# A change to a kernel

A Trainium2 kernel in raw Bass. Each change is traced through the code before it is run; then its result is given, and at the end why.

## The inputs

From the reference program:

~~~python
kernel_name = 'mk_macaron_d2_jaxref_r4_87f14c'
~~~

The reference program's inputs, by name, type and shape:

~~~text
L0_attn_x: float32 [4, 1024, 256]
L0_attn_W_qkv: float32 [768, 256]
L0_attn_W_o: float32 [256, 256]
L0_ffn_W_router: float32 [256, 4]
L0_ffn_W1: float32 [4, 256, 1024]
L0_ffn_b1: float32 [4, 1024]
L0_ffn_Wo: float32 [1024, 256]
L0_ffn_bo: float32 [256]
L0_ffn_ln_gamma: float32 [256]
L0_ffn_ln_beta: float32 [256]
L1_attn_Wqkv: float32 [256, 768]
L1_attn_bqkv: float32 [768]
L1_attn_gamma_q: float32 [256]
L1_attn_beta_q: float32 [256]
L1_attn_gamma_k: float32 [256]
L1_attn_beta_k: float32 [256]
L1_attn_Wo: float32 [256, 256]
L1_attn_bo: float32 [256]
L1_ffn_w_gate: float32 [704, 256]
L1_ffn_w_up: float32 [704, 256]
L1_ffn_w_down: float32 [256, 704]
~~~

## The kernel

This version passes the check below. Parts that the changes do not touch are left out, as marked.

~~~python
from contextlib import ExitStack
import concourse.bass as bass
from concourse import mybir
F32 = mybir.dt.float32
BF16 = mybir.dt.bfloat16
I32 = mybir.dt.int32
U32 = mybir.dt.uint32
ALU = mybir.AluOpType
ACT = mybir.ActivationFunctionType
AX = mybir.AxisListType
P = 128
BATCH, SEQ, D = 4, 1024, 256
TOKENS = BATCH * SEQ
TILES = TOKENS // P
BT = SEQ // P
KD = D // P
HEADS, HD = 16, 16
# ... lines 18 to 25 left out
BLOCK = 16
LN_EPS = 1e-5
# ... lines 28 to 31 left out
def pipeline(eng, n, stages, unroll=2):
    deepest = max(stage[0] for stage in stages)
    head = -(-(deepest + 2) // unroll) * unroll
    tail = n - n % unroll
    def step(s, static, phase):
        for k, stage, *every in stages:
            p = (phase - k) % unroll
            if (not static or 0 <= s - k < n) and (not every or p % every[0] == 0):
                stage(s - k, p)
    for s in range(min(head, n + deepest)):
        step(s, True, s % unroll)
    if tail > head:
        with eng.Fori(head, tail - unroll + 1, unroll) as s:
            for u in range(unroll):
                step(s + u if u else s, False, u)
    for s in range(max(tail, head), n + deepest):
        step(s, True, s % unroll)
def reuse(eng, sem, t, per=1, back=2):
    if not isinstance(t, int) or t >= back:
        eng.wait_ge(sem, (t - back + 1) * per)
class Chain:
    def __init__(self, eng, sem, per, pause=None, tiles=1):
        self.eng, self.sem, self.per, self.pause, self.tiles = eng, sem, per, pause, tiles
    def at(self, t):
        self.base, self.n = t * self.per, 0
        return self
    def done(self, ins):
        self.n += 1
        assert self.n <= self.per * self.tiles
        ins.then_inc(self.sem, 1)
    def link(self, ins):
        self.done(ins)
        self.eng.wait_ge(self.sem, self.base + self.n)
    def end(self):
        assert self.n == self.per * self.tiles, self.n
class Store:
    pass
def take_moments(dve, c, x, stats, moments, eps):
    dve.memset(c.pause, 0.0)
    c.link(dve.bn_stats(stats, x))
# ... lines 72 to 77 stand in the diff
    loaded, made, zeroed = sem("setup_loaded"), sem("setup_made"), sem("setup_zeroed")
    filled = sem("setup_slots_filled")
    with nc.Block() as block:
        LOADS = 12
        @block.sync
        def _(sp):
            x = st.x_in.rearrange("(t p) d -> p t d", p=P)
            for q in range(4):
                sp.dma_start(st.X[:, q * 8:q * 8 + 8, :], x[:, q * 8:q * 8 + 8, :]).then_inc(loaded, 16)
            sp.dma_start(st.w_router[:], st.router_in.rearrange("(k p) e -> p k e", p=P)).then_inc(loaded, 16)
            for row, src in ((st.bo_moe, st.bo_in), (st.gamma, st.gamma_in), (st.beta, st.beta_in)):
                sp.dma_start(row[:], src.partition_broadcast(P)).then_inc(loaded, 16)
            for w, src in ((st.wo_attn, st.wo_attn_in),):
# ... lines 91 to 100 left out
        def _(pool):
            pool.memset(st.ident[:], 0.0).then_inc(made, 1)
# ... lines 103 to 108 left out
            pool.memset(st.minus_half[:], -0.5).then_inc(made, 1)
            pool.memset(st.half[:], 0.5).then_inc(made, 1)
# ... lines 111 to 130 left out
        def _(dve):
            dve.memset(st.zeros[:], 0.0).then_inc(zeroed, 1)
            dve.wait_ge(loaded, 16 * LOADS)
            dve.tensor_scalar(st.gamma[:], st.gamma[:], 0.5, None, ALU.mult).then_inc(zeroed, 1)
            dve.tensor_scalar(st.beta[:], st.beta[:], 0.5, None, ALU.mult).then_inc(zeroed, 1)
def route_phase(nc, st, sem, tag, after_attention):
    normed, turned, evacuated = sem(tag + "normed"), sem(tag + "turned"), sem(tag + "evacuated")
    moment, rooted = sem(tag + "moment"), sem(tag + "rooted")
# ... lines 139 to 142 left out
    MOMENTS = 4 if after_attention else 3
    with ExitStack() as ctx:
        sb = lambda n, s, d=F32: ctx.enter_context(nc.sbuf_tensor(tag + n, s, d))
        ps = lambda n, s, d=F32: ctx.enter_context(nc.psum_tensor(tag + n, s, d))
        xn = [sb(f"xn{i}", [P, D]) for i in (0, 1)]
        stats = [sb(f"stats{i}", [P, 6]) for i in (0, 1)]
        moments = [sb(f"moments{i}", [P, 2]) for i in (0, 1)]
        rstd = [sb(f"rstd{i}", [P, 1]) for i in (0, 1)]
        xnT = [sb(f"xnT{i}", [P, KD, P]) for i in (0, 1)]
# ... lines 152 to 166 left out
        psT = [ps(f"psT{i}", [P, 512]) for i in (0, 1)]
        psL = [ps(f"psL{i}", [P, 512]) for i in (0, 1)]
        psA = [ps(f"psA{i}", [P, 512]) for i in (0, 1)]
# ... lines 170 to 173 left out
        def _(sp):
            if after_attention:
                with sp.Fori(0, BATCH) as b:
                    with sp.Fori(0, BT - 1, 2) as pair:
                        for p in (0, 1):
                            sp.wait_ge(ot_used, b * BT + pair + p + 1)
# ... lines 180 to 182 left out
        def _(dve):
            chain = Chain(dve, moment, MOMENTS, st.pause[:])
            def measure(t, p):
# ... lines 186 to 192 left out
            def norm(t, p):
                dve.wait_ge(rooted, t + 1)
                reuse(dve, turned, t)
                reuse(dve, kept, t)
                normalize(dve, xn[p][:], st.X[:, t, :], moments[p][:], rstd[p][:]).then_inc(normed, 1)
# ... lines 198 to 229 left out
            for e in range(EXPERTS):
                base = rank[:, e, :]
                ins = dve.scalar_tensor_tensor(out=filled[:, e, :], in0=first[:, e:e + 1].broadcast_to([P, TILES]),
# ... lines 233 to 247 left out
        def _(act):
            def evacuate(t, p):
                act.wait_ge(turned, t + 1)
                reuse(act, logit, t)
                act.activation(xnT[p][:].rearrange("p k q -> p (k q)"), psT[p][:, 0:D],
                               ACT.Copy).then_inc(evacuated, 1)
            pipeline(act, TILES, [(0, evacuate)])
        @block.gpsimd
        def _(pool):
            def root(t, p):
                pool.wait_ge(moment, MOMENTS * (t + 1))
                reuse(pool, normed, t)
                pool.tensor_tensor(rstd[p][:], moments[p][:, 1:2], st.minus_half[:], ALU.pow).then_inc(rooted, 1)
# ... lines 261 to 271 left out
        def _(pe):
            def project(t, p):
# ... lines 274 to 281 left out
            def turn(t, p):
# ... lines 283 to 302 left out
def expert_phase(nc, st, sem, tag):
    names = ("turned evacuated up biased gelu gturned gevac down out rooted normed scaled").split()
    turned, evacuated, up, biased, gelu, gturned, gevac, down, out, rooted, normed, scaled = (sem(tag + n) for n in names)
# ... lines 306 to 310 left out
    with ExitStack() as ctx:
        sb = lambda n, s, d=F32: ctx.enter_context(nc.sbuf_tensor(tag + n, s, d))
        ps = lambda n, s, d=F32: ctx.enter_context(nc.psum_tensor(tag + n, s, d))
# ... lines 314 to 322 left out
        stats = [sb(f"stats{i}", [P, 6]) for i in (0, 1)]
        moments = [sb(f"moments{i}", [P, 2]) for i in (0, 1)]
        rstd = [sb(f"rstd{i}", [P, 1]) for i in (0, 1)]
        psT = [ps(f"psT{i}", [P, 512]) for i in (0, 1)]
# ... lines 327 to 346 left out
        def _(pe):
            pe.wait_ge(w_in, 16)
            def turn(t, p):
# ... lines 350 to 378 left out
        def _(act):
            def evacuate(t, p):
# ... lines 381 to 394 left out
        def _(dve):
# ... lines 396 to 411 left out
            def norm(t, p):
# ... lines 413 to 416 left out
        def _(pool):
            chain = Chain(pool, scaled, SCALE)
            def root(t, p):
# ... lines 420 to 437 left out
def qkv_phase(nc, st, sem, tag):
    names = "moment rooted normed turned evacuated qk high rest cut v v_out".split()
    moment, rooted, normed, turned, evacuated, qk, high, rest, cut, v_ready, v_out = (sem(tag + n) for n in names)
    stored = [sem(tag + f"stored{i}") for i in (0, 1)]
    G = 4
    NG = TILES // G
    CH = 2 * D // P
    MOMENTS = 4
    with ExitStack() as ctx:
        sb = lambda n, s, d=F32: ctx.enter_context(nc.sbuf_tensor(tag + n, s, d))
        ps = lambda n, s, d=F32: ctx.enter_context(nc.psum_tensor(tag + n, s, d))
        stats = [sb(f"stats{i}", [P, 6]) for i in (0, 1)]
        moments = [sb(f"moments{i}", [P, G, 2]) for i in (0, 1)]
        rstd = [sb(f"rstd{i}", [P, G]) for i in (0, 1)]
        xn = [sb(f"xn{i}", [P, G, D]) for i in (0, 1)]
        xnT = [sb(f"xnT{i}", [P, KD, G * P]) for i in (0, 1)]
# ... lines 454 to 457 left out
        psT = [ps(f"psT{i}", [P, 512]) for i in (0, 1)]
        psQ = [ps(f"psQ{i}", [P, 512]) for i in (0, 1)]
# ... lines 460 to 462 left out
        def _(dve):
            chain = Chain(dve, moment, MOMENTS * G, st.pause[:])
            def measure(g, p):
# ... lines 466 to 472 left out
            def norm(g, p):
# ... lines 474 to 490 left out
        def _(pool):
            def root(g, p):
# ... lines 493 to 505 left out
        def _(sp):
            def store(g, p):
                for c in range(CH):
                    sp.wait_ge(cut, g * CH + c + 1)
                    side, half = c // KD, c % KD
# ... lines 511 to 518 left out
        def _(pe):
            def turn(g, p):
# ... lines 521 to 528 left out
            def project(g, p):
# ... lines 530 to 546 left out
        def _(act):
            def evacuate(g, p):
# ... lines 549 to 567 left out
def attention_phase(nc, st, sem, tag):
# ... lines 569 to 580 left out
    with ExitStack() as ctx:
        sb = lambda n, s, d=F32: ctx.enter_context(nc.sbuf_tensor(tag + n, s, d))
        ps = lambda n, s, d=F32: ctx.enter_context(nc.psum_tensor(tag + n, s, d))
# ... lines 584 to 596 left out
        psO = ps("psO", [P, SEQ])
# ... lines 598 to 667 left out
        def _(pe):
# ... lines 669 to 703 left out
            def weigh(it, p, kt):
# ... lines 705 to 741 left out
        def _(dve):
# ... lines 743 to 750 left out
            def close_max(it, p):
                c = chain.at(it)
                dve.wait_ge(reduced, it * RING + UNITS)
                half = BT // 2
# ... lines 755 to 759 left out
                flat = neg_max[:].rearrange("p h t -> p (h t)")
# ... lines 761 to 768 left out
            def invert(it, p):
# ... lines 770 to 772 left out
                dve.reciprocal(ri[:], psO[:]).then_inc(inverted, 1)
# ... lines 774 to 789 left out
        def _(act):
            def pair(it, p):
# ... lines 792 to 796 left out
            def exps(it, p, kt):
                for h in range(HG):
                    v = kt * HG + h
                    act.wait_ge(raised, it * BT * HG + v + 1)
                    if h == 0 and (not opening(it) or kt >= 2):
                        act.wait_ge(weighted, it * BT + kt - 1)
                    act.activation(PT[v % (2 * HG)][:, kt * P:], psE[v % 2][:, kt * P:], ACT.Exp,
                                   scale=float(HD) ** -0.5).then_inc(expd, 1)
            def take_out(it, p):
                act.wait_ge(weighted, BT * (it + 1))
                if not opening(it):
                    act.wait_ge(scaled, it)
                act.activation(ou[:], psO[:], ACT.Copy).then_inc(o_out, 1)
# ... lines 810 to 821 left out
    c.link(dve.tensor_reduce(scale, x, AX.X, ALU.max, apply_absolute_value=True))
# ... lines 823 to 827 left out
    c.link(dve.scalar_tensor_tensor(out=v, in0=v, scalar=1.0 - 2.0 ** -24, in1=m, op0=ALU.mult, op1=ALU.add))
    return wide(scale)
def fp4_weights_phase(nc, st, sem):
    loaded, quant, turned, out = (sem("fw_" + n) for n in ("loaded", "quant", "turned", "out"))
    with ExitStack() as ctx:
        sb = lambda n, s, d=F32: ctx.enter_context(nc.sbuf_tensor("fw_" + n, s, d))
# ... lines 834 to 839 left out
        ps = [ctx.enter_context(nc.psum_tensor(f"fw_ps{i}", [P, 512], F32)) for i in (0, 1)]
# ... lines 841 to 846 left out
        def _(sp):
# ... lines 848 to 855 left out
            sp.dma_start(st.lin_w[:], st.lin_qkv_in.rearrange("(k p) f -> p k f", p=P)).then_inc(loaded, 16)
            sp.dma_start(st.lin_wo[:], st.lin_wo_in.rearrange("(k p) f -> p k f", p=P)).then_inc(loaded, 16)
            sp.wait_ge(loaded, 16 * 13)
        @block.vector
        def _(dve):
# ... lines 861 to 866 left out
            for i, w in enumerate(raw):
# ... lines 868 to 870 left out
                vv, mm = (a[:, 0:n].rearrange("p (b e) -> p b e", e=BLOCK) for a in (v, m))
                back = quantize(dve, c, x, vv, mm, scale[:, 0:n // BLOCK], inverse[:, 0:n // BLOCK])
# ... lines 873 to 876 left out
        def _(pe):
            for n, (i, r, k) in enumerate(pieces):
                pe.wait_ge(quant, STEPS * (i + 1))
                if n >= 2:
                    pe.wait_ge(turned, n - 1)
                    pe.wait_ge(out, 1 + n - 1)
                pe.transpose(ps[n % 2][:, 0:P], raw[i][:, r, k * P:(k + 1) * P], st.ident[:]).then_inc(turned, 1)
        @block.scalar
        def _(act):
            for n, (i, r, k) in enumerate(pieces):
                act.wait_ge(turned, n + 1)
# ... lines 888 to 892 left out
                act.activation(dst, ps[n % 2][:, 0:width], ACT.Copy).then_inc(out, 1)
def fp4_ffn_phase(nc, st, sem, tag):
    names = ("moment rooted normq xdone turned evacuated gated silu multiplied hquant hdone hturned hevac down "
             "added padded").split()
    (moment, rooted, normq, xdone, turned, evacuated, gated, silu, multiplied, hquant, hdone, hturned, hevac, down,
     added, padded) = (sem(tag + n) for n in names)
    MOMENTS, NORMQ, XD, SIL, HQ, HD2 = 3, 4, 1, 2, 7, 2
    XB, HB = D // BLOCK, FI // BLOCK
    with ExitStack() as ctx:
        sb = lambda n, s, d=F32: ctx.enter_context(nc.sbuf_tensor(tag + n, s, d))
        ps = lambda n, s, d=F32: ctx.enter_context(nc.psum_tensor(tag + n, s, d))
        stats = [sb(f"stats{i}", [P, 2, 6]) for i in (0, 1)]
        moments = [sb(f"moments{i}", [P, 2, 2]) for i in (0, 1)]
        rstd = [sb(f"rstd{i}", [P, 2]) for i in (0, 1)]
        xn = sb("xn", [P, 2 * D])
# ... lines 908 to 922 left out
        psT = ps("psT", [P, 512])
        psGate = ps("psGate", [P, 1024])
        psUp = ps("psUp", [P, 1024])
        psH = ps("psH", [P, 1024])
        psY = ps("psY", [P, 512])
        blocked = lambda a: a.rearrange("p (b e) -> p b e", e=BLOCK)
        block = ctx.enter_context(nc.Block())
        @block.vector
        def _(dve):
            moment_chain = Chain(dve, moment, MOMENTS, st.pause[:], tiles=2)
            x_chain = Chain(dve, normq, NORMQ, tiles=2)
            h_chain = Chain(dve, hquant, HQ)
            for i in (0, 1):
                dve.memset(hq[i][:, FI:], 0.0).then_inc(padded, 1)
# ... lines 937 to 950 stand in the diff
                dve.wait_ge(rooted, t + 2)
                reuse(dve, xdone, t, XD, back=4)
                normalize(dve, xn[:, 0:D], st.X[:, t, :], moments[i][:, 0, :], rstd[i][:, 0:1])
                c.link(normalize(dve, xn[:, D:], st.X[:, t + 1, :], moments[i][:, 1, :], rstd[i][:, 1:2]))
                quantize(dve, c, blocked(xn[:]), blocked(xv[i][:]), blocked(xm[i][:]), xscale[i][:], xinv[:])
                c.end()
            def quantize_h(t, p):
                c, i = h_chain.at(t), p % 2
                dve.wait_ge(multiplied, t + 1)
                reuse(dve, hdone, t, HD2)
                quantize(dve, c, blocked(h[i][:]), blocked(hv[i][:]), blocked(hm[i][:]), hscale[i][:], hinv[:])
                c.end()
            def add(t, p):
                dve.wait_ge(down, t + 1)
                dve.scalar_tensor_tensor(out=st.X[:, t, :], in0=psY[:, 0:D], scalar=0.5, in1=st.X[:, t, :],
                                         op0=ALU.mult, op1=ALU.add).then_inc(added, 1)
            pipeline(dve, TILES, [(6, quantize_h), (8, add), (0, measure, 2), (2, norm_quantize, 2)], unroll=4)
        @block.gpsimd
        def _(pool):
            x_chain = Chain(pool, xdone, XD, tiles=2)
            h_chain = Chain(pool, hdone, HD2)
            def root(t, p):
                pool.wait_ge(moment, MOMENTS * (t + 2))
                reuse(pool, normq, t, NORMQ, back=4)
                for j in (0, 1):
                    pool.tensor_tensor(rstd[p // 2][:, j:j + 1], moments[p // 2][:, j, 1:2], st.minus_half[:],
                                       ALU.pow).then_inc(rooted, 1)
# ... lines 978 to 985 left out
            def multiply(t, p):
                pool.wait_ge(silu, SIL * (t + 1))
                reuse(pool, hquant, t, HQ)
                pool.tensor_tensor(h[p % 2][:], up[p % 2][:], sil[p % 2][:], ALU.mult).then_inc(multiplied, 1)
# ... lines 990 to 999 left out
        def _(act):
            silu_chain = Chain(act, silu, SIL)
            def evacuate(t, p):
                act.wait_ge(turned, t + 1)
                reuse(act, gated, t)
                act.activation(xqT[p % 2][:].rearrange("p k q -> p (k q)"), psT[:, 0:D], ACT.Copy).then_inc(evacuated, 1)
# ... lines 1006 to 1012 left out
            def evacuate_h(t, p):
                act.wait_ge(hturned, t + 1)
                reuse(act, down, t)
                act.activation(hqT[p % 2][:].rearrange("p k q -> p (k q)"), psH[:, 0:KF * P], ACT.Copy).then_inc(hevac, 1)
            pipeline(act, TILES, [(5, gate), (7, evacuate_h), (4, evacuate)], unroll=4)
        @block.tensor
        def _(pe):
            pe.wait_ge(padded, 2)
            def turn(t, p):
                pe.wait_ge(xdone, XD * (t - p % 2 + 2))
                reuse(pe, evacuated, t, back=1)
                for k in range(KD):
                    mm = pe.transpose(psT[:, k * P:(k + 1) * P], xq[p // 2][:, p % 2, k * P:(k + 1) * P], st.ident[:])
                mm.then_inc(turned, 1)
            def gate_up(t, p):
                pe.wait_ge(evacuated, t + 1)
                reuse(pe, silu, t, SIL, back=1)
# ... lines 1030 to 1033 left out
                mm.then_inc(gated, 1)
            def turn_h(t, p):
                pe.wait_ge(hdone, HD2 * (t + 1))
                reuse(pe, hevac, t, back=1)
                for k in range(KF):
                    mm = pe.transpose(psH[:, k * P:(k + 1) * P], hq[p % 2][:, k * P:(k + 1) * P], st.ident[:])
                mm.then_inc(hturned, 1)
            def down_proj(t, p):
                pe.wait_ge(hevac, t + 1)
                reuse(pe, added, t, back=1)
                for k in range(KF):
                    mm = pe.matmul(psY[:, 0:D], hqT[p % 2][:, k, :], st.w_down[:, k, :], start=k == 0, stop=k == KF - 1)
                mm.then_inc(down, 1)
# ... lines 1047 to 1057 stand in the diff
    with ExitStack() as ctx:
# ... lines 1059 to 1067 stand in the diff
        halfq = two("halfq", [P, KD, 2, P])
        at = two("at", [P, ROWG, 512])
        keep = sb("keep", [P, TILES + 1])
        odd_even = sb("odd_even", [P, 2])
        bdmask = sb("bdmask", [P, KD * CW])
        causal = sb("causal", [P, P])
        state, fresh = sb("state", [P, KD * CW]), sb("fresh", [P, KD * CW])
        denom, y = sb("denom", [P, HEADS]), two("y", [P, D])
        yT = two("yT", [P, KD, P])
        psA = [ps(f"psA{i}", [P, 512]) for i in range(ROWG)]
        psT, psQ, psW, psO = (ps(n, [P, 512]) for n in ("psT", "psQ", "psW", "psO"))
        block = ctx.enter_context(nc.Block())
        def head_at(rg, c, e):
            return c * (HEADS // KD) + 2 * rg + e
        @block.gpsimd
# ... lines 1083 to 1097 stand in the diff
                                   pattern=[[0, HD]], channel_multiplier=1).then_inc(preset, 1)
                n += 1
                pool.wait_ge(preset, n)
                pool.affine_select(out=a, in_=a, compare_op=ALU.is_ge, fill=0.0, base=HD * b + HD - 1,
                                   pattern=[[0, HD]], channel_multiplier=-1).then_inc(preset, 1)
                n += 1
                pool.wait_ge(preset, n)
                for c in range(KD):
                    pool.tensor_copy(bdmask[:, c * CW + b * VW:c * CW + b * VW + HD], a).then_inc(preset, 1)
                    pool.tensor_copy(bdmask[:, c * CW + b * VW + HD:c * CW + (b + 1) * VW], a[:, 0:1]
                                     ).then_inc(preset, 1)
                n += 2 * KD
                pool.wait_ge(preset, n)
                e = odd_even[:, b % 2:b % 2 + 1]
                pool.tensor_tensor(e, e, a[:, 0:1], ALU.add).then_inc(preset, 1)
                n += 1
                pool.wait_ge(preset, n)
            pool.tensor_copy(causal[:], st.upper[:]).then_inc(preset, 1)
            n += 1
            pool.wait_ge(preset, n)
# ... lines 1118 to 1171 stand in the diff
            def bias_qkv(t, p):
# ... lines 1173 to 1193 stand in the diff
                dve.wait_ge(weighted, t + 1)
                reuse(dve, yturned, t)
# ... lines 1196 to 1202 stand in the diff
                dve.wait_ge(update, t + 1)
                state_chain.at(t).link(dve.scalar_tensor_tensor(
                    out=fresh[:], in0=psW[:, 0:KD * CW], scalar=keep[:, bass.ds(t + 1, 1)], in1=bdmask[:],
                    op0=ALU.mult, op1=ALU.mult))
            def advance(t, p):
                c = state_chain.at(t)
                c.n = 1
                dve.wait_ge(weighted, t + 1)
                dve.wait_ge(stated, STATED * t + 1)
                c.link(dve.scalar_tensor_tensor(out=state[:], in0=state[:], scalar=keep[:, bass.ds(t + 1, 1)],
# ... lines 1213 to 1225 stand in the diff
            act.wait_ge(preset, 1000)
# ... lines 1227 to 1251 stand in the diff
            def turn(t, p):
                pe.wait_ge(normed, t + 1)
                reuse(pe, kevac, t, KEVAC, back=3)
# ... lines 1255 to 1261 stand in the diff
                reuse(pe, masked, t, MASKED, back=1)
# ... lines 1263 to 1336 stand in the diff
    st.router_in = ins["router_in"]
    st.w1_in = ins["w1_in"]
    st.b1_in = ins["b1_in"]
    st.wo_moe_in = ins["wo_moe_in"]
    st.bo_in = ins["bo_in"]
    st.gamma_in = ins["gamma_in"]
    st.beta_in = ins["beta_in"]
    st.qkv_in = ins["qkv_in"]
    st.wo_attn_in = ins["wo_attn_in"]
    st.w_gate_in = ins["w_gate_in"]
    st.w_up_in = ins["w_up_in"]
    st.w_down_in = ins["w_down_in"]
    st.lin_qkv_in = ins["lin_qkv_in"]
    st.lin_b_in = ins["lin_b_in"]
    st.lin_gq_in = ins["lin_gq_in"]
    st.lin_bq_in = ins["lin_bq_in"]
    st.lin_gk_in = ins["lin_gk_in"]
    st.lin_bk_in = ins["lin_bk_in"]
    st.lin_wo_in = ins["lin_wo_in"]
    st.lin_bo_in = ins["lin_bo_in"]
    def run(phase, *args):
        own = []
        def sem(name):
            own.append(nc.alloc_semaphore(name))
            return own[-1]
# ... lines 1362 to 1364 left out
    st.sorted_x = nc.dram_tensor("sorted_x", [SLOTS * P, D], F32, kind="Internal").ap()
    st.sorted_y = nc.dram_tensor("sorted_y", [SLOTS * P, D], F32, kind="Internal").ap()
    st.qk_parts = nc.dram_tensor("qk_parts", [3, 2, ITS, HG * HD, SEQ], BF16, kind="Internal").ap()
    st.attn_t = nc.dram_tensor("attn_t", [BATCH, GROUPS, P, SEQ], F32, kind="Internal").ap()
    with ExitStack() as ctx:
        def sb(name, shape, dt=F32):
            return ctx.enter_context(nc.sbuf_tensor(name, shape, dt))
        st.X = sb("X", [P, TILES, D])
        st.ident = sb("ident", [P, P])
        st.ident_bf = sb("ident_bf", [P, P], BF16)
        st.ones = sb("ones", [P, P])
        st.upper = sb("upper", [P, P])
        st.hide_k_after_q = sb("hide_k_after_q", [P, P], BF16)
        st.hide_q_before_k = sb("hide_q_before_k", [P, P], BF16)
        st.pick_sum = sb("pick_sum", [P, P])
        st.zeros = sb("zeros", [P, D])
        st.minus_half = sb("minus_half", [P, 1])
        st.half = sb("half", [P, 1])
        st.pause = sb("pause", [P, 1])
        st.w_router = sb("w_router", [P, KD, EXPERTS])
        st.slot = sb("slot", [P, TILES], U32)
        st.expert_of = sb("expert_of", [P, SLOTS], I32)
        st.iota_i = sb("iota_i", [P, SLOTS], I32)
        st.iota_f = sb("iota_f", [P, SLOTS])
# ... lines 1389 to 1409 left out
        st.w_gate = sb("w_gate", [P, KD, FI])
        st.w_up = sb("w_up", [P, KD, FI])
        st.w_down = sb("w_down", [P, KF, D])
        st.lin_w = sb("lin_w", [P, KD, 3 * D])
        st.lin_wo = sb("lin_wo", [P, KD, D])
        st.lin_bias = sb("lin_bias", [P, 3 * D])
        st.lin_gamma = sb("lin_gamma", [P, 2 * D])
        st.lin_beta = sb("lin_beta", [P, 2 * D])
        st.lin_bo = sb("lin_bo", [P, D])
# ... lines 1419 to 1423 left out
def add_phase(nc, st, sem):
    added = sem("gathered_added")
    with nc.Block() as block:
        @block.vector
        def _(dve):
            dve.tensor_tensor(st.X[:], st.X[:], st.gathered[:], ALU.add).then_inc(added, 1)
            dve.wait_ge(added, 1)
def finish_phase(nc, st, sem, out):
    written = sem("written")
    with nc.Block() as block:
        @block.sync
        def _(sp):
            y = out.rearrange("(t p) d -> p t d", p=P)
            for q in range(4):
                sp.dma_start(y[:, q * 8:q * 8 + 8, :], st.X[:, q * 8:q * 8 + 8, :]).then_inc(written, 16)
            sp.wait_ge(written, 16 * 4)
def kernel(**inputs):
# ... lines 1441 to 1472 left out
    ins = {k: nc.dram_tensor(k, v.shape, _mybir.dt.from_np(v.dtype), kind="ExternalInput").ap()
# ... lines 1474 to 1478 left out
~~~

## The check

Each version is built for the chip and then run in the instruction-level simulator with its race detector on. The run must end, and the outputs must be finite and agree with the reference within bounds. A version can fail by a data race, a semaphore race, a deadlock, NaN or inf, wrong values, a read of memory that it has not written, or a refusal by the build. The simulator fills memory that was never written with NaN and refuses most reads of bytes that still belong to an earlier tile.

## Change 1, to the kernel above

~~~diff
--- before.py
+++ after.py
@@ -72,6 +72,15 @@
     dve.memset(c.pause, 0.0)
     c.link(dve.bn_aggr(moments, stats))
     c.done(dve.tensor_scalar(moments[:, 1:2], moments[:, 1:2], eps, None, ALU.add))
+def take_moments_of_pair(dve, c, X, t, stats, moments, eps):
+    dve.memset(c.pause, 0.0)
+    c.done(dve.bn_stats(stats[:, 0, :], X[:, t, :]))
+    c.link(dve.bn_stats(stats[:, 1, :], X[:, t + 1, :]))
+    dve.memset(c.pause, 0.0)
+    c.done(dve.bn_aggr(moments[:, 0, :], stats[:, 0, :]))
+    c.link(dve.bn_aggr(moments[:, 1, :], stats[:, 1, :]))
+    for j in (0, 1):
+        c.done(dve.tensor_scalar(moments[:, j, 1:2], moments[:, j, 1:2], eps, None, ALU.add))
 def normalize(dve, xn, x, moments, rstd):
     return dve.tensor_scalar(xn, x, moments[:, 0:1], rstd, ALU.subtract, ALU.mult)
 def setup_phase(nc, st, sem):
@@ -937,14 +946,7 @@
             def measure(t, p):
                 c, i = moment_chain.at(t), p // 2
                 reuse(dve, rooted, t, back=4)
-                dve.memset(c.pause, 0.0)
-                c.done(dve.bn_stats(stats[i][:, 0, :], st.X[:, t, :]))
-                c.link(dve.bn_stats(stats[i][:, 1, :], st.X[:, t + 1, :]))
-                dve.memset(c.pause, 0.0)
-                c.done(dve.bn_aggr(moments[i][:, 0, :], stats[i][:, 0, :]))
-                c.link(dve.bn_aggr(moments[i][:, 1, :], stats[i][:, 1, :]))
-                c.done(dve.tensor_scalar(moments[i][:, 0, 1:2], moments[i][:, 0, 1:2], LN_EPS, None, ALU.add))
-                c.done(dve.tensor_scalar(moments[i][:, 1, 1:2], moments[i][:, 1, 1:2], LN_EPS, None, ALU.add))
+                take_moments_of_pair(dve, c, st.X, t, stats[i], moments[i], LN_EPS)
                 c.end()
             def norm_quantize(t, p):
                 c, i = x_chain.at(t), p // 2
@@ -1047,11 +1049,11 @@
             pipeline(pe, TILES, [(5, gate_up), (7, turn_h), (4, turn), (8, down_proj)], unroll=4)
 def linear_attention_phase(nc, st, sem, tag):
     names = ("moment rooted normed turned evacuated qkv biased rooted2 scaled affine squared kturned kevac "
-             "pairs masked weighted update stated divided yturned yevac out added preset").split()
+             "pairs masked weighted update stated divided yturned yevac out added shifted preset").split()
     (moment, rooted, normed, turned, evacuated, qkv, biased, rooted2, scaled, affine, squared, kturned, kevac,
      pairs, masked, weighted, update, stated, divided, yturned, yevac, out, added,
-     preset) = (sem(tag + n) for n in names)
-    MOMENTS, BIAS, SCALED, AFFINE, KEVAC, MASKED, STATED, DIVIDED, ADDED = 3, 7, 4, 2, 3, 4, 2, 3, 2
+     shifted, preset) = (sem(tag + n) for n in names)
+    MOMENTS, BIAS, SCALED, AFFINE, KEVAC, MASKED, STATED, DIVIDED, ADDED = 3, 7, 4, 2, 3, 4, 2, 3, 1
     VW = HD + 1
     CW = HEADS // KD * VW
     ROWG = 4
@@ -1059,9 +1061,9 @@
         sb = lambda n, s, d=F32: ctx.enter_context(nc.sbuf_tensor(tag + n, s, d))
         ps = lambda n, s, d=F32: ctx.enter_context(nc.psum_tensor(tag + n, s, d))
         two = lambda n, s, d=F32: [sb(f"{n}{i}", s, d) for i in (0, 1)]
-        stats, moments, rstd = two("stats", [P, 6]), two("moments", [P, 2]), two("rstd", [P, 1])
-        xn, xnT = two("xn", [P, D]), two("xnT", [P, KD, P])
-        qk, vv = two("qk", [P, 2, D]), two("vv", [P, HEADS, VW])
+        stats, moments, rstd = two("stats", [P, 2, 6]), two("moments", [P, 2, 2]), two("rstd", [P, 2])
+        xn, xnT = two("xn", [P, 2, D]), two("xnT", [P, KD, P])
+        qk, vv = two("qk", [P, 2, D]), [sb(f"vv{i}", [P, HEADS, VW]) for i in range(4)]
         stats2, moments2, rstd2 = two("stats2", [P, 2, 6]), two("moments2", [P, 2, 2]), two("rstd2", [P, 2])
         qn, ker = two("qn", [P, 2, D]), two("ker", [P, 2, D])
         kerT = two("kerT", [P, 2, KD, P])
@@ -1083,15 +1085,15 @@
         def _(pool):
             pool.memset(odd_even[:], 0.0).then_inc(preset, 1)
             pool.memset(bdmask[:], 0.0).then_inc(preset, 1)
-            for i in (0, 1):
+            for i in range(4):
                 pool.memset(vv[i][:], 1.0).then_inc(preset, 1)
             pool.memset(state[:], 0.0).then_inc(preset, 1)
             pool.memset(keep[:], 1.0).then_inc(preset, 1)
-            pool.wait_ge(preset, 6)
+            pool.wait_ge(preset, 8)
             pool.memset(keep[:, 0:TILES + 1:BT], 0.0).then_inc(preset, 1)
             pool.memset(y[0][:, 0:P], 1.0).then_inc(preset, 1)
-            pool.wait_ge(preset, 8)
-            n = 8
+            pool.wait_ge(preset, 10)
+            n = 10
             for b in range(HEADS // KD):
                 a = y[0][:, b * HD:(b + 1) * HD]
                 pool.affine_select(out=a, in_=a, compare_op=ALU.is_ge, fill=0.0, base=-HD * b,
@@ -1118,54 +1120,61 @@
             pool.sem_inc(preset, 1000)
             affine_chain = Chain(pool, affine, AFFINE)
             def root(t, p):
-                pool.wait_ge(moment, MOMENTS * (t + 1))
-                reuse(pool, normed, t)
-                pool.tensor_tensor(rstd[p][:], moments[p][:, 1:2], st.minus_half[:], ALU.pow).then_inc(rooted, 1)
+                pool.wait_ge(moment, MOMENTS * (t + 2))
+                reuse(pool, normed, t, back=4)
+                for j in (0, 1):
+                    pool.tensor_tensor(rstd[p // 2][:, j:j + 1], moments[p // 2][:, j, 1:2], st.minus_half[:],
+                                       ALU.pow).then_inc(rooted, 1)
+            def shift(t, p):
+                pool.wait_ge(normed, t - p % 2 + 2)
+                pool.tensor_tensor(st.X[:, t, :], st.X[:, t, :], st.lin_bo[:], ALU.add).then_inc(shifted, 1)
             def root_qk(t, p):
                 pool.wait_ge(biased, BIAS * (t + 1))
                 reuse(pool, scaled, t, SCALED)
-                pool.tensor_tensor(rstd2[p][:], moments2[p][:, :, 1], st.half[:].broadcast_to([P, 2]),
+                pool.tensor_tensor(rstd2[p % 2][:], moments2[p % 2][:, :, 1], st.half[:].broadcast_to([P, 2]),
                                    ALU.pow).then_inc(rooted2, 1)
             def affine_qk(t, p):
                 c = affine_chain.at(t)
                 pool.wait_ge(scaled, SCALED * (t + 1))
-                flat = qn[p][:].rearrange("p a d -> p (a d)")
+                flat = qn[p % 2][:].rearrange("p a d -> p (a d)")
                 c.link(pool.tensor_tensor(flat, flat, st.lin_gamma[:], ALU.mult))
                 c.done(pool.tensor_tensor(flat, flat, st.lin_beta[:], ALU.add))
                 c.end()
-            pipeline(pool, TILES, [(0, root), (2, root_qk), (3, affine_qk)])
+            pipeline(pool, TILES, [(5, affine_qk), (4, root_qk), (3, shift), (1, root, 2)], unroll=4)
         @block.vector
         def _(dve):
-            moment_chain = Chain(dve, moment, MOMENTS, st.pause[:])
+            moment_chain = Chain(dve, moment, MOMENTS, st.pause[:], tiles=2)
             bias_chain = Chain(dve, biased, BIAS)
             scale_chain, mask_chain = Chain(dve, scaled, SCALED), Chain(dve, masked, MASKED)
             state_chain, divide_chain = Chain(dve, stated, STATED), Chain(dve, divided, DIVIDED)
-            add_chain = Chain(dve, added, ADDED)
             dve.wait_ge(preset, 1000)
             def measure(t, p):
-                c = moment_chain.at(t)
-                reuse(dve, rooted, t)
-                take_moments(dve, c, st.X[:, t, :], stats[p][:], moments[p][:], LN_EPS)
+                c, i = moment_chain.at(t), p // 2
+                reuse(dve, rooted, t, back=4)
+                take_moments_of_pair(dve, c, st.X, t, stats[i], moments[i], LN_EPS)
                 c.end()
             def norm(t, p):
-                dve.wait_ge(rooted, t + 1)
-                reuse(dve, turned, t)
-                normalize(dve, xn[p][:], st.X[:, t, :], moments[p][:], rstd[p][:]).then_inc(normed, 1)
+                i = p // 2
+                dve.wait_ge(rooted, t + 2)
+                reuse(dve, turned, t, back=3)
+                for j in (0, 1):
+                    normalize(dve, xn[i][:, j, :], st.X[:, t + j if j else t, :], moments[i][:, j, :],
+                              rstd[i][:, j:j + 1]).then_inc(normed, 1)
             def scale_qk(t, p):
                 c = scale_chain.at(t)
                 dve.wait_ge(rooted2, t + 1)
                 reuse(dve, squared, t)
-                c.link(dve.tensor_scalar(rstd2[p][:], rstd2[p][:], 1e-6, None, ALU.add))
-                c.link(dve.reciprocal(rstd2[p][:], rstd2[p][:]))
+                c.link(dve.tensor_scalar(rstd2[p % 2][:], rstd2[p % 2][:], 1e-6, None, ALU.add))
+                c.link(dve.reciprocal(rstd2[p % 2][:], rstd2[p % 2][:]))
                 for a in (0, 1):
-                    c.done(normalize(dve, qn[p][:, a, :], qk[p][:, a, :], moments2[p][:, a, :], rstd2[p][:, a:a + 1]))
+                    c.done(normalize(dve, qn[p % 2][:, a, :], qk[p % 2][:, a, :], moments2[p % 2][:, a, :], rstd2[p % 2][:, a:a + 1]))
                 c.end()
             def mask_pairs(t, p):
                 c = mask_chain.at(t)
                 dve.wait_ge(pairs, t + 1)
                 reuse(dve, weighted, t)
                 for rg in range(ROWG):
-                    c.done(dve.tensor_tensor(at[p][:, rg, :].rearrange("p (a q) -> p a q", a=4),
+                    c.done(dve.tensor_tensor(at[p % 2][:, rg, :].rearrange("p (a q) -> p a q", a=4),
                                              psA[rg][:].rearrange("p (a q) -> p a q", a=4),
                                              causal[:].unsqueeze(1).broadcast_to([P, 4, P]), ALU.mult))
                 c.end()
@@ -1173,21 +1182,21 @@
                 c = bias_chain.at(t)
                 dve.wait_ge(qkv, t + 1)
                 reuse(dve, scaled, t, SCALED)
-                reuse(dve, weighted, t)
-                reuse(dve, update, t)
-                c.done(dve.tensor_tensor(qk[p][:].rearrange("p a d -> p (a d)"), psQ[:], st.lin_bias[:, 0:2 * D],
+                reuse(dve, weighted, t, back=4)
+                reuse(dve, update, t, back=4)
+                c.done(dve.tensor_tensor(qk[p % 2][:].rearrange("p a d -> p (a d)"), psQ[:], st.lin_bias[:, 0:2 * D],
                                          ALU.add))
                 c.link(dve.tensor_tensor(vv[p][:, :, 0:HD], psW[:, 0:D].rearrange("p (h d) -> p h d", d=HD),
                                          st.lin_bias[:, 2 * D:].rearrange("p (h d) -> p h d", d=HD), ALU.add))
                 dve.memset(st.pause[:], 0.0)
                 for a in (0, 1):
-                    ins = dve.bn_stats(stats2[p][:, a, :], qk[p][:, a, :])
+                    ins = dve.bn_stats(stats2[p % 2][:, a, :], qk[p % 2][:, a, :])
                     (c.link if a else c.done)(ins)
                 dve.memset(st.pause[:], 0.0)
                 for a in (0, 1):
-                    ins = dve.bn_aggr(moments2[p][:, a, :], stats2[p][:, a, :])
+                    ins = dve.bn_aggr(moments2[p % 2][:, a, :], stats2[p % 2][:, a, :])
                     (c.link if a else c.done)(ins)
-                c.done(dve.tensor_scalar(moments2[p][:, :, 1], moments2[p][:, :, 1], D / (D - 1.0), None, ALU.mult))
+                c.done(dve.tensor_scalar(moments2[p % 2][:, :, 1], moments2[p % 2][:, :, 1], D / (D - 1.0), None, ALU.mult))
                 c.end()
             def divide(t, p):
                 c = divide_chain.at(t)
@@ -1196,7 +1205,7 @@
                 o = psO[:, 0:KD * CW].rearrange("p (h w) -> p h w", w=VW)
                 c.link(dve.tensor_scalar(denom[:], o[:, :, HD], 1e-6, None, ALU.add))
                 c.link(dve.reciprocal(denom[:], denom[:]))
-                c.done(dve.tensor_tensor(y[p][:].rearrange("p (h d) -> p h d", d=HD), o[:, :, 0:HD],
+                c.done(dve.tensor_tensor(y[p % 2][:].rearrange("p (h d) -> p h d", d=HD), o[:, :, 0:HD],
                                          denom[:].unsqueeze(2).broadcast_to([P, HEADS, HD]), ALU.mult))
                 c.end()
             def take_update(t, p):
@@ -1213,13 +1222,11 @@
                                                 in1=fresh[:], op0=ALU.mult, op1=ALU.add))
                 c.end()
             def add(t, p):
-                c = add_chain.at(t)
                 dve.wait_ge(out, t + 1)
-                c.link(dve.tensor_tensor(st.X[:, t, :], psW[:, 0:D], st.X[:, t, :], ALU.add))
-                c.done(dve.tensor_tensor(st.X[:, t, :], st.X[:, t, :], st.lin_bo[:], ALU.add))
-                c.end()
-            pipeline(dve, TILES, [(0, measure), (1, norm), (4, take_update), (3, scale_qk), (4, mask_pairs), (2, bias_qkv),
-                                  (4, divide), (4, advance), (6, add)])
+                dve.wait_ge(shifted, t + 1)
+                dve.tensor_tensor(st.X[:, t, :], psW[:, 0:D], st.X[:, t, :], ALU.add).then_inc(added, 1)
+            pipeline(dve, TILES, [(7, take_update), (5, scale_qk), (7, mask_pairs), (4, bias_qkv), (7, divide),
+                                  (7, advance), (9, add), (0, measure, 2), (2, norm, 2)], unroll=4)
         @block.scalar
         def _(act):
             kevac_chain = Chain(act, kevac, KEVAC)
@@ -1227,25 +1234,25 @@
             def evacuate(t, p):
                 act.wait_ge(turned, t + 1)
                 reuse(act, qkv, t)
-                act.activation(xnT[p][:].rearrange("p k q -> p (k q)"), psT[:, 0:D], ACT.Copy).then_inc(evacuated, 1)
+                act.activation(xnT[p % 2][:].rearrange("p k q -> p (k q)"), psT[:, 0:D], ACT.Copy).then_inc(evacuated, 1)
             def square(t, p):
                 act.wait_ge(affine, AFFINE * (t + 1))
                 reuse(act, update, t)
-                act.activation(ker[p][:], qn[p][:], ACT.Square).then_inc(squared, 1)
+                act.activation(ker[p % 2][:], qn[p % 2][:], ACT.Square).then_inc(squared, 1)
             def evacuate_ker(t, p):
                 c = kevac_chain.at(t)
                 act.wait_ge(kturned, t + 1)
                 reuse(act, weighted, t)
-                c.done(act.activation(kerT[p][:].rearrange("p a k q -> p (a k q)"), psT[:], ACT.Copy))
+                c.done(act.activation(kerT[p % 2][:].rearrange("p a k q -> p (a k q)"), psT[:], ACT.Copy))
                 for e in (0, 1):
-                    c.done(act.activation(halfq[p][:, :, e, :], psT[:, 0:D].rearrange("p (k q) -> p k q", k=KD),
+                    c.done(act.activation(halfq[p % 2][:, :, e, :], psT[:, 0:D].rearrange("p (k q) -> p k q", k=KD),
                                           ACT.Copy, scale=odd_even[:, e:e + 1]))
                 c.end()
             def evacuate_y(t, p):
                 act.wait_ge(yturned, t + 1)
                 reuse(act, out, t)
-                act.activation(yT[p][:].rearrange("p k q -> p (k q)"), psT[:, 0:D], ACT.Copy).then_inc(yevac, 1)
-            pipeline(act, TILES, [(0, evacuate), (4, evacuate_y), (2, square), (2, evacuate_ker)])
+                act.activation(yT[p % 2][:].rearrange("p k q -> p (k q)"), psT[:, 0:D], ACT.Copy).then_inc(yevac, 1)
+            pipeline(act, TILES, [(6, evacuate_ker), (3, evacuate), (8, evacuate_y), (5, square)], unroll=4)
         @block.tensor
         def _(pe):
             pe.wait_ge(preset, 1000)
@@ -1255,7 +1262,7 @@
                 if isinstance(t, int) and 1 <= t < 3:
                     pe.wait_ge(evacuated, t)
                 for k in range(KD):
-                    mm = pe.transpose(psT[:, k * P:(k + 1) * P], xn[p][:, k * P:(k + 1) * P], st.ident[:])
+                    mm = pe.transpose(psT[:, k * P:(k + 1) * P], xn[p // 2][:, p % 2, k * P:(k + 1) * P], st.ident[:])
                 mm.then_inc(turned, 1)
             def pair(t, p):
                 pe.wait_ge(kevac, KEVAC * (t + 1))
@@ -1263,74 +1270,76 @@
                 for c in range(KD):
                     for rg in range(ROWG):
                         rows = slice(32 * rg, 32 * rg + 32)
-                        mm = pe.matmul(psA[rg][:, c * 2 * P:(c + 1) * 2 * P], kerT[p][rows, 1, c, :],
-                                       halfq[p][rows, c, :, :].rearrange("p e q -> p (e q)"), start=True, stop=True)
+                        mm = pe.matmul(psA[rg][:, c * 2 * P:(c + 1) * 2 * P], kerT[p % 2][rows, 1, c, :],
+                                       halfq[p % 2][rows, c, :, :].rearrange("p e q -> p (e q)"), start=True, stop=True)
                 mm.then_inc(pairs, 1)
             def project(t, p):
                 pe.wait_ge(evacuated, t + 1)
                 if not isinstance(t, int) or t >= 1:
                     pe.wait_ge(biased, BIAS * (t - 1) + 1)
-                if not isinstance(t, int) or t >= 2:
-                    pe.wait_ge(stated, STATED * (t - 2) + 1)
-                elif t == 1:
-                    pe.wait_ge(biased, BIAS)
+                if not isinstance(t, int) or t >= 3:
+                    pe.wait_ge(stated, STATED * (t - 3) + 1)
+                elif t >= 1:
+                    pe.wait_ge(biased, BIAS * (t - 1) + 2)
                 for k in range(KD):
-                    pe.matmul(psQ[:], xnT[p][:, k, :], st.lin_w[:, k, 0:2 * D], start=k == 0, stop=k == KD - 1)
+                    pe.matmul(psQ[:], xnT[p % 2][:, k, :], st.lin_w[:, k, 0:2 * D], start=k == 0, stop=k == KD - 1)
                 for k in range(KD):
-                    mm = pe.matmul(psW[:, 0:D], xnT[p][:, k, :], st.lin_w[:, k, 2 * D:], start=k == 0, stop=k == KD - 1)
+                    mm = pe.matmul(psW[:, 0:D], xnT[p % 2][:, k, :], st.lin_w[:, k, 2 * D:], start=k == 0, stop=k == KD - 1)
                 mm.then_inc(qkv, 1)
             def weigh(t, p):
                 pe.wait_ge(masked, MASKED * (t + 1))
                 reuse(pe, divided, t, DIVIDED, back=1)
                 reuse(pe, stated, t, STATED, back=1)
                 for c in range(KD):
-                    pe.matmul(psO[:, c * CW:(c + 1) * CW], kerT[p][:, 0, c, :], state[:, c * CW:(c + 1) * CW],
+                    pe.matmul(psO[:, c * CW:(c + 1) * CW], kerT[p % 2][:, 0, c, :], state[:, c * CW:(c + 1) * CW],
                               start=c == 0, stop=False, skip_group_check=True)
                 for rg in range(ROWG):
                     for c in range(KD):
                         for e in (0, 1):
                             h = head_at(rg, c, e)
-                            mm = pe.matmul(psO[:, h * VW:(h + 1) * VW], at[p][:, rg, (2 * c + e) * P:(2 * c + e + 1) * P],
+                            mm = pe.matmul(psO[:, h * VW:(h + 1) * VW], at[p % 2][:, rg, (2 * c + e) * P:(2 * c + e + 1) * P],
                                            vv[p][:, h, :], start=False, stop=True, skip_group_check=True)
                 mm.then_inc(weighted, 1)
             def updates(t, p):
                 reuse(pe, added, t, ADDED, back=3)
                 if isinstance(t, int) and t < 3:
-                    pe.wait_ge(biased, BIAS * (t + 2))
+                    pe.wait_ge(biased, BIAS * (t + 2) + 2)
                 for c in range(KD):
-                    mm = pe.matmul(psW[:, c * CW:(c + 1) * CW], ker[p][:, 1, c * P:(c + 1) * P],
+                    mm = pe.matmul(psW[:, c * CW:(c + 1) * CW], ker[p % 2][:, 1, c * P:(c + 1) * P],
                                    vv[p][:, c * (HEADS // KD):(c + 1) * (HEADS // KD), :].rearrange("p h w -> p (h w)"),
                                    start=c == 0, stop=True, skip_group_check=True)
                 mm.then_inc(update, 1)
             def out_proj(t, p):
                 pe.wait_ge(yevac, t + 1)
-                pe.wait_ge(biased, BIAS * (min(t + 5, TILES) if isinstance(t, int) else t + 5))
-                if isinstance(t, int) and t + 4 >= TILES:
-                    pe.wait_ge(stated, STATED * min(t + 3, TILES))
-                if isinstance(t, int) and t + 2 >= TILES:
+                pe.wait_ge(biased, BIAS * (min(t + 5, TILES - 1) if isinstance(t, int) else t + 5) + 2)
+                if isinstance(t, int) and t + 5 >= TILES:
+                    pe.wait_ge(stated, STATED * min(t + 2, TILES - 1) + 1)
+                if isinstance(t, int) and t + 3 >= TILES:
                     pe.wait_ge(added, ADDED * t)
                 for k in range(KD):
-                    mm = pe.matmul(psW[:, 0:D], yT[p][:, k, :], st.lin_wo[:, k, :], start=k == 0, stop=k == KD - 1)
+                    mm = pe.matmul(psW[:, 0:D], yT[p % 2][:, k, :], st.lin_wo[:, k, :], start=k == 0, stop=k == KD - 1)
                 mm.then_inc(out, 1)
             def turn_y(t, p):
                 pe.wait_ge(divided, DIVIDED * (t + 1))
-                pe.wait_ge(evacuated, min(t + 5, TILES) if isinstance(t, int) else t + 5)
-                if isinstance(t, int) and t + 4 >= TILES:
-                    pe.wait_ge(kevac, KEVAC * min(t + 2, TILES))
+                pe.wait_ge(evacuated, min(t + 6, TILES) if isinstance(t, int) else t + 6)
+                if isinstance(t, int) and t + 5 >= TILES:
+                    pe.wait_ge(kevac, KEVAC * min(t + 3, TILES))
+                if isinstance(t, int) and t + 2 >= TILES:
+                    pe.wait_ge(yevac, t)
                 for k in range(KD):
-                    mm = pe.transpose(psT[:, k * P:(k + 1) * P], y[p][:, k * P:(k + 1) * P], st.ident[:])
+                    mm = pe.transpose(psT[:, k * P:(k + 1) * P], y[p % 2][:, k * P:(k + 1) * P], st.ident[:])
                 mm.then_inc(yturned, 1)
             def turn_ker(t, p):
                 pe.wait_ge(squared, t + 1)
                 pe.wait_ge(evacuated, min(t + 3, TILES) if isinstance(t, int) else t + 3)
-                reuse(pe, yevac, t)
+                reuse(pe, yevac, t, back=3)
                 for a in (0, 1):
                     for k in range(KD):
                         mm = pe.transpose(psT[:, (a * KD + k) * P:(a * KD + k + 1) * P],
-                                          ker[p][:, a, k * P:(k + 1) * P], st.ident[:])
+                                          ker[p % 2][:, a, k * P:(k + 1) * P], st.ident[:])
                 mm.then_inc(kturned, 1)
-            pipeline(pe, TILES, [(0, turn), (3, updates), (3, pair), (1, project), (3, weigh), (5, out_proj),
-                                 (4, turn_y), (2, turn_ker)])
+            pipeline(pe, TILES, [(6, turn_ker), (7, updates), (7, pair), (3, turn), (4, project), (8, turn_y),
+                                 (7, weigh), (9, out_proj)], unroll=4)
 def build(nc, ins, out):
     st = Store()
     st.x_in = ins["x_in"]
~~~

### Trace

1. Diff in order.
 - `take_moments_of_pair` is added, and the FFN `measure` calls it.
 - Semaphore `shifted` is added, and ADDED becomes 1.
 - `stats`, `moments`, `rstd` and `xn` hold a pair per slot. `vv` has four slots.
 - Preset waits become 8 and 10.
 - Pool: paired `root`, and a new `shift` on `st.X`.
 - DVE: paired `measure` and `norm`, `vv` reuse back=4, and a one-instruction `add`.
 - All engines: new stage distances, unroll=4, `p % 2` slots.
 - PE: new waits guarding psT and psW.

2. Helper. It issues two bn_stats, two bn_aggr and two tensor_scalar, in the removed block's order, so 6 increments = MOMENTS*2. The `link` after the second bn_stats waits for base+2, which covers both. At t=4 base is 12, and tiles 0..3 gave 12. The FFN is unchanged in effect.

3. Preset. 2 + 4 + state + keep = 8, then two more = 10. All four `vv` get ones before `pool.sem_inc(preset, 1000)`, so column HD of slots 2 and 3 is written before it is read. The count n before that increment stays far under 1000.

4. Stage steps, for step s.
 - DVE: take_update(s-7), scale(s-5), mask(s-7), bias(s-4), divide(s-7), advance(s-7), add(s-9), measure(s), norm(s-2).
 - Pool: affine(s-5), root_qk(s-4), shift(s-3), root(s-1).
 - ACT: evacuate_ker(s-6), evacuate(s-3), evacuate_y(s-8), square(s-5).
 - PE: turn_ker(s-6), updates(s-7), pair(s-7), turn(s-3), project(s-4), turn_y(s-8), weigh(s-7), out_proj(s-9).
 Heads are 12, 8, 12 and 12, all multiples of 4, and tail is 32, so p = t mod 4 everywhere. Paired stages run only for even p; the last are measure(30) at s=30, root(30) at s=31 and norm(30) at s=32.

5. Is `moments` overwritten under root? measure(4) waits only for rooted ≥ 1, while root(0) raises it twice. j=1 looks open. However, norm(0) ran on DVE at step 2 with `dve.wait_ge(rooted, t + 2)` = 2, before measure(4) at step 4. In general norm(t-4) has already waited for t-2, so both reads are over.

6. Is `rstd` overwritten under norm? root(4) waits `reuse(pool, normed, t, back=4)`, normed ≥ 1, and norm(0) gives 2. The column for j=1 is not covered by that line. Pool order puts shift(1) at step 4 and shift(2) at step 5 ahead of root(4). shift(1) waits 1-1+2 = 2. Middle trip, t=16: shift(13) waits 13-1+2 = 14, which is norm(12) complete. The Trainium skill calls the GpSimd queue FIFO, and this wait stands on that queue, so the gap closes.

7. `xn`: norm(4) waits turned ≥ 2, which is tiles 0 and 1, the old pair in slot 0. turn(t) reads `xn[p // 2][:, p % 2, ...]` after normed ≥ t+1, and norm increments j=0 then j=1. Correct.

8. `shift` against readers of X. shift(0) waits normed ≥ 2, after both normalizes; measure of that pair finished earlier, since root waited for moment 6. add(t) waits shifted ≥ t+1. Both operands of the Pool add are in SBUF, which GpSimd may access. `lin_bo` was already read in this phase, so its load belongs to an earlier phase. The bias is added once, before the projection instead of after; only rounding differs.

9. `vv`: bias(t) overwrites tile t-4 and waits weighted and update ≥ t-3. At t=4 both need 1. PE readers use `vv[p]` with the same p. Two-slot buffers: qk waits scaled(t-2), qn waits squared(t-2), ker waits update(t-2) (turn_ker is earlier on PE, and matmuls complete in order), kerT, halfq and at wait weighted(t-2), y waits yturned, yT waits out, xnT waits qkv. moments2 of t-2 was read by root_qk before scale_qk(t-2), which stands earlier on DVE. All close.

10. psW order in a middle step, s=20: updates(13), take_update(13), project(16), bias(16), out_proj(11), add(11).
 - updates(13) waits added ≥ 11, which is add(10).
 - project(16) waits stated ≥ 2*13+1, which is take_update(13).
 - out_proj(11) waits biased ≥ 7*16+2, which is bias(16)'s second instruction, the psW read.
 First trips: project(1) waits biased 2; project(3) waits stated 1; updates(0) waits 7*2+2 = 16, which is bias(2), the project before it. Tail: out_proj(27) at step 36 waits stated 2*29+1, its newest writer being updates(29). out_proj(29) waits stated 63; out_proj(30) waits added 30, which is add(29). No DVE read of this bank meets a PE write.

11. psT order in a step: turn_ker(s-6), evacuate_ker, turn(s-3), evacuate, turn_y(s-8), evacuate_y.
 - turn(14) waits kevac ≥ 3*12, which is tile 11 complete.
 - turn_y(9) waits evacuated ≥ 15, which is tile 14.
 - turn_ker(12), next step, waits yevac ≥ 10, which is tile 9.
 First: turn(1) and turn(2) wait for evacuated 1 and 2; turn_ker(0) waits evacuated 3. Tail: turn_y(27) waits kevac 3*30; turn_y(30) waits yevac 30. Closed. psQ is guarded by biased 7*(t-1)+1, psA by masked and psO by divided, each one tile back.

12. Can the queues lock up? PE turn_ker(s-6) needs ACT work of step s-1. project(s-4) needs take_update(s-7), first on DVE, which needs updates(s-7), earlier on PE. bias(s-4) needs that project; weigh(s-7) needs mask(s-7), ahead of bias on DVE; out_proj needs bias. turn_y needs ACT evacuate(s-3), which stands after evacuate_ker(s-6) and needs turn(s-3), all earlier on PE. evacuate_y(s-8) follows turn_y. square(s-5) needs Pool affine(s-5), which needs DVE scale(s-5), which needs root_qk(s-5) from Pool step s-1. Pool root_qk(s-4) needs bias(s-4); DVE norm(s-2) needs root(s-2) from Pool step s-1. Every edge points backward in step or queue order, so there is no cycle. In the tail, targets are clamped: out_proj's biased target at TILES-1, turn_y's evacuated at 32.

13. Accumulation: `state` advances after weighted ≥ t+1, and weigh(t+1) waits stated 2*(t+1), so no stale or early state is read. `fresh` is rewritten on DVE only after the linked advance(t-1).

14. Space: xn adds 2048 bytes, vv 2176, small tiles 72, about 4.2 KiB per partition. The phase's own tiles come to roughly 55 KiB; the persistent total rests on left-out lines and cannot be formed. PSUM stays at eight banks. One semaphore is added.

15. Weighing: no certain or possible fault was met. The riskiest access is root's rewrite of `rstd` column 1, closed by `pool.wait_ge(normed, t - p % 2 + 2)` in shift ahead of it on the same queue. The forecast is a pass; the remaining doubt is the unprinted SBUF total.

Verdict before the run: it passes the check (chance of passing: 89 in 100).

### Result

The version passed the check.

## Why change 1 passed

A near version deadlocked:

~~~text
DeadlockException: Deadlock detected!
simulate(): machine quiescent with 13 timeline(s) still parked — deadlock:
  Core 0: PE waits for DVE, DVE waits for PE.
  The program has branches, so an instruction said to be still to come may never run.
  Core 0: PE is stuck at I-14396 (Matmult, kernel.py:1320): l_stated (Sem117) is 60 and must be >= 61. DVE I-13148 (TensorScalarPtr, kernel.py:1213) would add 1, but comes 2 instructions after I-13145, where DVE is stuck; 3 more instructions would add to it.
[cut]
~~~

From that version to this one:

~~~diff
--- before.py
+++ after.py
@@ -1314,5 +1314,5 @@
                 pe.wait_ge(biased, BIAS * (min(t + 5, TILES - 1) if isinstance(t, int) else t + 5) + 2)
                 if isinstance(t, int) and t + 5 >= TILES:
-                    pe.wait_ge(stated, STATED * min(t + 3, TILES - 1) + 1)
+                    pe.wait_ge(stated, STATED * min(t + 2, TILES - 1) + 1)
                 if isinstance(t, int) and t + 3 >= TILES:
                     pe.wait_ge(added, ADDED * t)
~~~

The easiest place to break is the tail of psW reuse in `out_proj`, where no later projection is left to cover the update reads. Its target is `pe.wait_ge(stated, STATED * min(t + 2, TILES - 1) + 1)`.

PE runs (7, updates) before (9, out_proj) in a step. So at `out_proj(27)`, step 36, the newest issued update is tile 29, and the target 2*29+1 = 59 is raised by `take_update(29)`. That is enough: tile 29's product has been read out of psW before the projection overwrites it. Tiles 28 and 29 ask for 61 and 63, from updates 30 and 31 at steps 37 and 38. Tiles 30 and 31 stay at 63.

The near version used `t + 3`. At tile 27 that asks for 2*30+1 = 61, the increment of `take_update(30)`. It needs `updates(30)`, which PE issues at step 37, behind the blocked `out_proj(27)`. The message agrees: `l_stated` "is 60 and must be >= 61", that is, tiles 0 to 29 with two increments each. I-13148 is the scalar_tensor_tensor of `take_update`. DVE's I-13145 is likely in `add(27)`, waiting for `out`; the printed part of the message does not name its wait.

The rule comes from the code and the message: an in-order queue cannot wait for work that depends on its own later instruction.

On a chip. No chip run of this version is shown, and a pass in the simulator leaves that open.

The trace in hindsight. The forecast was right. Step 10 decided it: `out_proj(27)` at step 36 waits 2*29+1, "its newest writer being updates(29)", the exact bound the near version exceeded. Step 12 tests the cycle in a general step and handles the tail by clamps only, without the stated target. The result settles step 14's doubt over the unprinted SBUF total, since the build accepted it.

To carry over. When pipeline distances change, take each wait special to the tail and check, at its first tail trip, that the awaited increment depends only on instructions issued earlier on the waiting engine, and that it still covers the last access to the shared bank.
